# A change to a kernel

A Trainium2 kernel in raw Bass. Each change is traced through the code before it is run; then its result is given, and at the end why.

## The inputs

From the reference program:

~~~python
kernel_name = 'mk_gnn_ffn_d1_gnn_r8_dd4e93'
~~~

The reference program's inputs, by name, type and shape:

~~~text
x: float32 [6250, 256]
src: int32 [100000]
dst: int32 [100000]
edge_weight: float32 [100000]
L0_gnn_W1: float32 [256, 256]
L0_gnn_b1: float32 [256]
L0_gnn_W2: float32 [256, 256]
L0_gnn_b2: float32 [256]
L0_gnn_gamma: float32 [256]
L0_gnn_beta: float32 [256]
L0_ffn_gate_w: float32 [256, 8]
L0_ffn_gate_b: float32 [8]
L0_ffn_W1: float32 [8, 256, 512]
L0_ffn_b1: float32 [8, 512]
L0_ffn_W2: float32 [8, 512, 256]
L0_ffn_b2: float32 [8, 256]
~~~

## The kernel

This version passes the check below. Parts that the changes do not touch are left out, as marked.

~~~python
from contextlib import ExitStack, contextmanager
import concourse.bass as bass
from concourse import mybir
F32 = mybir.dt.float32
I32 = mybir.dt.int32
BF16 = mybir.dt.bfloat16
ALU = mybir.AluOpType
ACT = mybir.ActivationFunctionType
AX_X = mybir.AxisListType.X
P = 128
CH = 7
GT = 14
OH = 8
WIN = 448
DG = 16
BG = 4
RW = 256
HALO = 48
MAXIN = 40
DQ = 7
KEY = 8192
ASLOTS = 7
SLOTS = (5, 6)
LOOPED = 26
XSLOTS = 8
XLEAD = 6
SLACK = 80
SCALED = 4
HOTS = 3
LN_EPS = 1e-05
BN_EPS = 1e-05
class Chain:
    def __init__(self, eng, sem):
        self.eng, self.sem, self.n, self.steps = eng, sem, 0, 0
    def __call__(self, ins):
        ins.then_inc(self.sem, 1)
        self.n, self.steps = self.n + 1, self.steps + 1
        self.eng.wait_ge(self.sem, self.n)
    @contextmanager
    def loop(self, count, steps):
        base, before = self.n, self.steps
        with self.eng.Fori(0, count) as i:
            self.n = i * steps + base
            yield i
            assert self.steps - before == steps, (self.steps - before, steps)
        self.n = base + steps * count
def gnn_ffn(nc, x, src, dst, edge_weight, g_W1, g_b1, g_W2, g_b2, g_gamma, g_beta,
            gate_w, gate_b, e_W1, e_b1, e_W2, e_b2, out):
    N, D = x.shape
    E = src.shape[0]
    NX, _, H = e_W1.shape
    KC = D // P
    HC = H // P
    NT = -(-N // P)
    TAIL = N - (NT - 1) * P
    NP = NT * P
    NCH = NT // CH
    ET = -(-E // (P * 2 * GT)) * 2 * GT
    NG = ET // GT
    RB = -(-(ET + 2 * GT) // P)
    EC = RB * P
    EFULL = E // P // P
    EROWS = E // P - EFULL * P
    EREST = E - (EFULL * P + EROWS) * P
    NW = NP // WIN
    FT = (2 * N + NX * (P - 1)) // P
    assert NT == NCH * CH and NP == NW * WIN and EFULL == RB - 1 and ET % (2 * OH) == 0 and KC == 2
    NB = DG // BG
    DT = DG * GT
    DR = DT * P // RW
    BW = BG * P
    CELLS = NB * NP * BW
    UNITS = NB * NT
    PACE = GT * P * N // E
    GG = NG - DG
    assert NG % (2 * DQ) == 0 and DQ * GT * P <= 2 * GT * D + 2 * GT * P + ASLOTS * BG * P
    RH = HALO + RW + HALO
    HW = RW // 2
# ... lines 79 to 81 left out
    pairs = nc.dram_tensor("pair_weights", (CELLS + DT * P, 1), F32, kind="Internal").ap()
    y_tab = [nc.dram_tensor(f"conv{n}_rows", (NP, D), F32, kind="Internal").ap() for n in range(2)]
    rows_x = nc.dram_tensor("rows_for_experts", (NP + P, D + 4), F32, kind="Internal").ap()
    with ExitStack() as ctx:
        def sb(name, cols, dt=F32):
            return ctx.enter_context(nc.sbuf_tensor(name, [P, cols], dt))
        def sem(name):
            return ctx.enter_context(nc.semaphore(name))
        X = sb("X", NT * D)
        ACC = sb("ACC", KC * NP)
        arena = sb("arena", NX * (KC * H + HC * D))
        acc = ACC[:, :].rearrange("p (c n) -> p c n", c=KC)
        edge_row = [arena[:, n * EC:(n + 1) * EC] for n in range(8)]
        src_row, dst_row, w_row = edge_row[0].bitcast(I32), edge_row[1].bitcast(I32), edge_row[2]
        src_rowf, dst_rowf = edge_row[3], edge_row[4]
        dst_lo, dst_hi, dint = edge_row[5], edge_row[6], edge_row[7].bitcast(I32)
        at = 2 * GT * D
        G = arena[:, 0:at]
        S = arena[:, at:at + 2 * GT * P]
        eqw = arena[:, at:at + 8 * RW]
        wsum = arena[:, at + 8 * RW:at + 9 * RW]
        cell, hop = [arena[:, at + (9 + n) * RW:at + (9 + n) * RW + DT] for n in range(2)]
        assert 11 * RW <= 2 * GT * P
        at += 2 * GT * P
        A_in = arena[:, at:at + ASLOTS * BW]
        early_at = [A_in] + [G[:, h * GT * D:(h + 1) * GT * D] for h in range(2)]
        assert GT * D == ASLOTS * BW
        rows_at = at + ASLOTS * BW
        XS = arena[:, rows_at:rows_at + max(SLOTS) * D]
        assert rows_at + max(SLOTS) * D <= NX * (KC * H + HC * D)
        src_h, dst_h, w_h, key_h = [arena[:, rows_at + n * RH:rows_at + (n + 1) * RH] for n in range(4)]
        src_h, dst_h = src_h.bitcast(I32), dst_h.bitcast(I32)
        rows_at += 4 * RH
        cell_at, spare_at = [arena[:, rows_at + n * DT:rows_at + (n + 1) * DT] for n in range(2)]
        assert rows_at + 2 * DT <= NX * (KC * H + HC * D)
        LO = arena[:, at:at + 2 * OH * P]
        at += 2 * OH * P
        HI = arena[:, at:at + 2 * OH * NT]
        w1s = arena[:, 0:4 * KC * H]
        w2e = arena[:, NX * KC * H:NX * (KC * H + HC * D)]
        at = 0
        def early(cols, dt=F32):
            nonlocal at
            n = cols if dt == F32 else cols // 2
            at += n
            return ACC[:, at - n:at].bitcast(dt) if dt != F32 else ACC[:, at - n:at]
        lob = arena[:, 0:DQ * GT * P].bitcast(BF16)
        iota_b = early(GT * P, BF16)
        lo_b, second = early(EC, BF16), early(EC, BF16)
# ... lines 131 to 145 left out
        def late(cols, dt=F32):
            nonlocal at
            n = -(-cols // 2) if dt == BF16 else cols
            at += n
            a = ACC[:, at - n:at]
            return a if dt == F32 else a.bitcast(dt)[:, 0:cols]
        DX = D + 4
        T8 = NT * NX
        XN = late(2 * CH * DX)
# ... lines 155 to 182 left out
        ident, before, ones, not_pad = [sb(n, P) for n in ("ident", "before", "ones", "not_pad")]
        zeros = sb("zeros", D)
# ... lines 185 to 210 left out
        psum = ctx.enter_context(nc.psum_tensor("psum", [P, 8, 512], F32))
        def bank(b, cols, n=1):
            return psum[:, b:b + n, :].rearrange("p b f -> p (b f)")[:, 0:cols]
# ... lines 214 to 223 left out
        var_set, sd_set, sc_set = sem("var_set"), sem("sd_set"), sem("sc_set")
        lob_ready, deg_summed, deg_spread, deg_turned = [sem(n) for n in ("lob_ready", "deg_summed", "deg_spread", "deg_turned")]
        moments_set, y_ready, y0_act, y0_dve = [sem(n) for n in ("moments_set", "y_ready", "y0_act", "y0_dve")]
# ... lines 227 to 232 left out
        unit_ready, blank = sem("unit_ready"), sem("blank")
        early_in = [sem(f"early_in{n}") for n in range(3)]
        dense_used, dense_added = sem("dense_used"), sem("dense_added")
# ... lines 236 to 251 left out
        xn_ready, choice_set, choice_in = sem("xn_ready"), sem("choice_set"), sem("choice_in")
        xn_stored = [sem(f"xn_stored{n}") for n in range(2)]
        total_set, iota7_set = sem("total_set"), sem("iota7_set")
        hot_ready, hot_used, slots_done = sem("hot_ready"), sem("hot_used"), sem("slots_done")
        hot_at, hot_place, hot_tile = sem("hot_at"), sem("hot_place"), sem("hot_tile")
        slots_set, row_weights, yb_ready = [
            sem(n) for n in ("slots_set", "row_weights", "yb_ready")]
        may_add = sem("may_add")
        added_out = [sem(f"added_out{n}") for n in range(4)]
        xs_in = [sem(f"xs_in{n}") for n in range(XSLOTS // 2)]
        w1_in = [sem(f"w1_in{n}") for n in range(4)]
        f_turned, f_copied, h_done, h_act, o_done, ys_ready = [sem(n) for n in ("f_turned", "f_copied", "h_done", "h_act", "o_done", "ys_ready")]
        LOADS = 9
        ROW_LOADS = 8
        BEFORE = (63, 0)
        assert BEFORE[0] % ASLOTS == 0 and NT % ASLOTS == 0 and (UNITS - BEFORE[0]) % ASLOTS == 0
        SETS = -(-NT // 4)
        MORE = (3, 4)
        assert all(2 * m % SLOTS[n] == 0 for n, m in enumerate(SLOTS)) and LOOPED % 2 == 0
        TURN_LAG = 3
        def region(q):
            return (q - BEFORE[0] // ASLOTS + 1) % 3
        def units_of(layer):
            n, plan = BEFORE[layer], []
            for g in range(GG):
                m = min(SLOTS[layer] if g < LOOPED else MORE[layer], UNITS - n) if g < GG - 1 else UNITS - n
                plan.append((n, m))
                n += m
            return plan
        def finished(g):
            return NT if g == NG else max(0, min(NT, (PACE * g - SLACK) // P))
        def blocks_under(t):
            g = next(g for g in range(NG + 1) if finished(g) > t)
            under = [d for d in range(min(g, DG)) if PACE * d + SLACK + P > P * t]
            return under[-1] // BG + 1 if under else 0
        def finish_of(layer):
            plan = units_of(layer)
# ... lines 289 to 307 left out
        FINISH = [finish_of(layer) for layer in range(2)]
        SLOT_CH = [(NCH + 1) // 2, NCH // 2]
        FFN_TURNS = (FT - 2) // XSLOTS
        Y_DVE = 4
        def sliding(row, at, n, step, width):
            a = row[:, at:at + 1]
            return bass.AP(a.tensor, a.offset, [a.ap[0], [step, n], [1, width]])
        def by_eights(eng, step):
            for j in range(XSLOTS):
                step(j, j)
            with eng.Fori(1, FFN_TURNS) as i:
                for u in range(XSLOTS):
                    step(i * XSLOTS + u, u)
            for j in range(XSLOTS * FFN_TURNS, FT):
                step(j, j % XSLOTS)
        def slot(n):
            return ring[:, n * D:(n + 1) * D]
        def turned(j):
            return bank((0, 1, 3, 4, 5, 6, 7)[j], D)
        def hot_parts(c):
            rows = slice(c * CH, (c + 1) * CH)
            at = hot_hi[c % HOTS].rearrange("p (n t) -> p n t", t=CH)
            node = hot_node[c % HOTS].rearrange("p (t k n) -> p t k n", t=CH, k=2)
            return rows, at, node
        def rows_of(table, c, tiles=CH):
            return table[bass.ds(c * (CH * P), tiles * P), :].rearrange("(t p) d -> p t d", p=P)
        def tile3(ap, n=CH):
            return ap.rearrange("p (t d) -> p t d", t=n)
        with nc.Block() as block:
            @block.sync
            def _(sp):
# ... lines 339 to 357 left out
                def load_x():
                    for c in range(NCH):
                        if c < NCH - 1:
                            sp.dma_start(tile3(X[:, c * CH * D:(c + 1) * CH * D]), rows_of(x, c)).then_inc(ld_x[c], 16)
                        else:
                            t0 = (NT - 1) * D
                            sp.dma_start(tile3(X[:, c * CH * D:t0], CH - 1), rows_of(x, c, CH - 1)).then_inc(ld_x[c], 16)
                            sp.dma_start(X[0:TAIL, t0:t0 + D], x[(NT - 1) * P:N, :]).then_inc(ld_x[c], 16)
                for b in range(NB):
                    if b == 1:
                        load_x()
                    sp.dma_start(pairs[b * NP * BW:(b + 1) * NP * BW, :].rearrange("(p r c) o -> p r (c o)", p=P, c=D),
                                 zeros[:, :].unsqueeze(1).broadcast_to([P, NP * BW // (P * D), D])).then_inc(filled[b], 16)
                sp.dma_start(rows_x[NP:NP + P, 0:D], zeros[:, :]).then_inc(spare_zeroed, 16)
                sp.dma_start(rows_x[NP:NP + P, D:DX], zeros[:, 0:DX - D]).then_inc(spare_zeroed, 16)
                sp.wait_ge(flag_set, 1)
                general = sp.value_load(flag_i[0:1, 0:1], min_val=0, max_val=1)
                def load_early():
                    for q in range(BEFORE[0] // ASLOTS):
                        n = q * ASLOTS
                        if n % NT == 0:
                            sp.wait_ge(paired[n // NT], 16 * BG * GT)
                        if q >= 3:
                            sp.wait_ge(dense_used, (q - 2) * ASLOTS)
                        sp.dma_start(early_at[region(q)].rearrange("p (u c) -> p u c", c=BW),
                                     pairs[n * P * BW:(n + ASLOTS) * P * BW, :].rearrange("(u p c) o -> p u (c o)", p=P, c=BW)
                                     ).then_inc(early_in[region(q)], 16)
                def load_pairs(layer):
                    for n in range(BEFORE[layer], UNITS):
# ... lines 387 to 390 left out
                        if q >= SLOTS[layer]:
                            sp.wait_ge(dense_used, m - SLOTS[layer] + 1)
                        else:
                            sp.wait_ge(dense_used, UNITS if layer else n - ASLOTS + 1)
                        sp.dma_start(A_in[:, u * BW:(u + 1) * BW],
                                     pairs[n * P * BW:(n + 1) * P * BW, :].rearrange("(p c) o -> p (c o)", c=BW)
                                     ).then_inc(a_in[u], 16)
                for c in range(NCH):
                    sp.wait_ge(y0_dve, Y_DVE * (c + 1))
                    sp.wait_ge(y0_act, (CH - Y_DVE) * (c + 1))
                    sp.dma_start(rows_of(y_tab[0], c), tile3(X[:, c * CH * D:(c + 1) * CH * D])).then_inc(y_stored[c % 2], 16)
                with sp.If(general == 0):
# ... lines 403 to 407 left out
                with sp.If(general == 0):
                    load_pairs(1)
                    sp.wait_ge(dense_used, 2 * UNITS)
                sp.wait_ge(self_turned, 2 * NT)
                for n in range(2):
                    sp.wait_ge(y_stored[n], 32 * SLOT_CH[n])
                load_x()
                sp.dma_start(X[TAIL:P, (NT - 1) * D:NT * D], zeros[TAIL:P, :]).then_inc(ld_x[NCH - 1], 16)
                sp.wait_ge(agg_done, 2)
                for e in range(NX):
# ... lines 418 to 432 left out
                def first_weights(n):
                    e = sp.value_load(texp_i[0:1, n:n + 1], min_val=0, max_val=NX - 1)
                    if n >= 4:
                        sp.wait_ge(h_done, n - 3)
                    sp.dma_start(w1s[:, n % 4 * KC * H:(n % 4 + 1) * KC * H].rearrange("p (c h) -> p c h", c=KC),
                                 e_W1[bass.ds(e, 1), :, :].rearrange("e (c p) h -> p (e c) h", p=P)).then_inc(w1_in[n % 4], 16)
# ... lines 439 to 446 left out
            def _(pool):
# ... lines 448 to 471 left out
                def take_turn(sem_turn, n, at=0):
                    pool.wait_ge(sem_turn, n)
                    g.tensor_tensor(turns[:, at:at + 1], zeros[:, 0:1], zeros[:, 1:2], ALU.add).then_inc(sem_turn, 1)
                pool.sem_inc(gen_turn, 1)
                pool.wait_ge(pads_set, 5)
# ... lines 477 to 489 left out
                for layer in range(2):
                    for n in range(2):
                        pool.wait_ge(y_stored[n], 16 * SLOT_CH[n] * (layer + 1))
                    with pool.If(general == 0):
                        for k in range(GG):
                            if k >= 2:
                                pool.wait_ge(summed, GG * layer + k - 1)
                            elif layer == 0:
                                pool.wait_ge(dense_used, BEFORE[0] - (2 - k) * ASLOTS)
                            for j in range(GT):
                                n, t = k % 2 * GT + j, (DG + k) * GT + j
# ... lines 501 to 549 left out
                def gather(n):
                    u = n % XSLOTS
                    if n >= XSLOTS:
                        pool.wait_ge(f_turned, n - XSLOTS + 1)
                        pool.wait_ge(row_weights, (n - XSLOTS) * 3 + 2)
                    pool.indirect_dma_start(xs[:, u * DX:(u + 1) * DX], None, rows_x,
                                            bass.IndirectOffsetOnAxis(slot_i[:, n:n + 1], 0)).then_inc(xs_in[u // 2], 16)
                def scatter_add(n):
                    u = n % 4
                    pool.wait_ge(ys_ready, n + 1)
                    if n >= 4:
                        other = pool.value_load(gate_i[0:1, n:n + 1], min_val=0, max_val=16)
                    for earlier in range(max(0, n - 3), n):
                        pool.wait_ge(added_out[earlier % 4], 16 if earlier < 4 else other + 16 * (earlier // 4))
                    if n > 4:
                        pool.sem_inc(may_add, 1)
                    pool.indirect_dma_start(out, bass.IndirectOffsetOnAxis(slot_i[:, n:n + 1], 0),
                                            ys[:, u * D:(u + 1) * D], None, bounds_check=N - 1, oob_is_err=False,
                                            compute_op=ALU.add).then_inc(added_out[u], 16)
# ... lines 569 to 577 left out
            def _(act):
# ... lines 579 to 606 left out
                for c in range(NCH):
                    for j in range(Y_DVE, CH):
                        t = CH * c + j
                        a.activation(X[:, t * D:(t + 1) * D], X[:, t * D:(t + 1) * D], ACT.Identity,
                                     bias=nb[:, t:t + 1], scale=sc[:, t:t + 1]).then_inc(y0_act, 1)
                def rows_ready(layer, i):
                    t = FINISH[layer][0][i]
                    act.wait_ge(lin_used, NT * layer + i + 1)
                    if layer == 0:
                        if i == 0:
                            for n in range(2):
                                act.wait_ge(y_stored[n], 16 * SLOT_CH[n])
                        a.activation(X[:, t * D:(t + 1) * D], tmp[:, (i % 2) * D:(i % 2 + 1) * D], ACT.Relu,
                                     scale=dinv[:, t:t + 1]).then_inc(y_ready, 1)
                    else:
                        if i == 0:
                            act.wait_ge(shift_set, 1)
                        if i >= 2:
                            act.wait_ge(sq_used, i - 1)
                        a.activation(ln[:, (i % 2) * D:(i % 2 + 1) * D].rearrange("p (c n) -> p c n", c=KC),
                                     acc[:, :, t * P:(t + 1) * P], ACT.Square).then_inc(sq_ready, 1)
                def stage_rows(layer, n):
                    b, t = divmod(n, NT)
                    q = n - BEFORE[layer]
                    u = q % SLOTS[layer]
                    uses = len(range(u, UNITS - BEFORE[0], SLOTS[0])) if layer and u < SLOTS[0] else 0
                    act.wait_ge(a_in[u], 16 * (uses + q // SLOTS[layer] + 1))
                    if t == 0:
                        act.wait_ge(blank, NB * layer + b)
                    a.activation(XS[:, u * D:(u + 1) * D], X[:, t * D:(t + 1) * D], ACT.Copy).then_inc(unit_ready, 1)
                act.wait_ge(y0_dve, Y_DVE * NCH)
                general = act.value_load(flag_i[0:1, 0:1], min_val=0, max_val=1)
                for layer in range(2):
                    with act.If(general == 0):
                        for n in range(units_of(layer)[0][1]):
                            stage_rows(layer, BEFORE[layer] + n)
                        for k in range(GG):
                            for i in FINISH[layer][1][k]:
                                rows_ready(layer, i)
                            if k + 1 < GG:
                                first_unit, units = units_of(layer)[k + 1]
                                for n in range(first_unit, first_unit + units):
                                    stage_rows(layer, n)
                        for i in range(NT - len(FINISH[layer][2]), NT):
                            rows_ready(layer, i)
                    with act.Else():
                        for i in range(NT):
                            rows_ready(layer, i)
                def norm_x(c):
                    act.wait_ge(ld_x[c], 80 if c == NCH - 1 else 32)
                    if c >= 2:
                        act.wait_ge(lb_used, c - 1)
                    for j in range(CH):
                        q = c * CH + j
                        a.activation(slot(c % 2 * CH + j), X[:, q * D:(q + 1) * D], ACT.Identity,
                                     bias=nmr[:, q:q + 1], scale=rstd[:, q:q + 1]).then_inc(ln_ready, 1)
                def copy_turned(c):
                    for j in range(CH):
                        q = c * CH + j
                        act.wait_ge(n_turned, q + 1)
                        a.activation(acc[:, :, q * P:(q + 1) * P], turned(j).rearrange("p (c n) -> p c n", c=KC),
                                     ACT.Copy).then_inc(n_copied, 1)
                act.wait_ge(agg_done, 2)
                norm_x(0)
# ... lines 671 to 688 left out
                def expert_rows(c):
                    if c >= 2:
                        act.wait_ge(xn_stored[c % 2], 16 * (c // 2))
                    for j in range(CH):
                        n, t = (c % 2) * CH + j, CH * c + j
                        a.activation(XN[:, n * DX:n * DX + D], X[:, t * D:(t + 1) * D], ACT.Identity,
                                     bias=nmr[:, t:t + 1], scale=rstd[:, t:t + 1]).then_inc(xn_ready, 1)
                def places(c):
                    _, at, node = hot_parts(c)
                    act.wait_ge(hot_at, c + 1)
                    a.activation(node[:, :, 0], at.rearrange("p n t -> p t n"), ACT.Copy,
                                 scale=place[:, 0:1]).then_inc(hot_place, 1)
# ... lines 701 to 706 left out
                def gelu(j, slot):
                    e = act.value_load(texp_i[0:1, bass.ds(j, 1)], min_val=0, max_val=NX - 1)
                    act.wait_ge(h_done, j + 1)
                    if not isinstance(j, int) or j >= 1:
                        act.wait_ge(o_done, j)
                    for c in range(HC):
                        ins = a.activation(hT[:, slot * H + c * P:slot * H + (c + 1) * P],
                                           psum[:, 2 + slot, c * P:(c + 1) * P], ACT.Gelu,
                                           bias=b1e[:, bass.ds(e * HC + c, 1)])
                    ins.then_inc(h_act, 1)
                def ffn_step(j, u):
                    if not isinstance(j, int) or j + 1 < FT:
                        gelu(j + 1, (u + 1) % 2)
                    act.wait_ge(yb_ready, j + 1)
                    y = u % 4
                    if not isinstance(j, int):
                        act.wait_ge(added_out[y], (j - y) * 4)
                    elif j >= 4:
                        act.wait_ge(added_out[y], j // 4 * 16)
                    a.activation(ys[:, y * D:(y + 1) * D], yb[:, (u % 2) * D:(u % 2 + 1) * D], ACT.Copy,
                                 scale=wcol[:, y:y + 1]).then_inc(ys_ready, 1)
# ... lines 728 to 731 left out
            def _(dve):
# ... lines 733 to 738 left out
                v.memset(X[:, (NT - 1) * D:NT * D], 0.0).then_inc(pads_set, 1)
                v.memset(zeros[:, :], 0.0).then_inc(pads_set, 1)
                v.memset(src_h[:, 0:HALO], -1).then_inc(pads_set, 1)
                v.memset(dst_h[:, 0:HALO], -1).then_inc(pads_set, 1)
# ... lines 743 to 789 left out
                SPAN = HALO + HW
# ... lines 791 to 794 left out
                def by_half(ap, h):
                    return ap.rearrange("p (r h) -> p h r", h=2)[:, h]
# ... lines 797 to 897 left out
                chain(v.tensor_scalar(mask[:, :], deg[:, :], 0.0, None, ALU.is_gt))
                v.tensor_scalar(deg[:, :], deg[:, :], 1e-30, None, ALU.max).then_inc(var_set, 1)
                dve.wait_ge(sd_set, 2)
                v.reciprocal(nb[:, :], rstd[:, :])
# ... lines 902 to 913 left out
                def take_self(layer, n, t, b):
                    dve.wait_ge(self_turned, NT * layer + n + 1)
                    v.tensor_copy(acc[:, :, t * P:(t + 1) * P],
                                  bank(b + n % 2, D).rearrange("p (c n) -> p c n", c=KC)).then_inc(self_added, 1)
# ... lines 918 to 941 left out
                def add_square(i):
                    dve.wait_ge(sq_ready, i + 1)
                    sq = ln[:, (i % 2) * D:(i % 2 + 1) * D]
                    if i == 0:
                        v.tensor_copy(sq_sum, sq).then_inc(sq_used, 1)
                    else:
                        dve.wait_ge(sq_used, i)
                        v.tensor_tensor(sq_sum, sq_sum, sq, ALU.add).then_inc(sq_used, 1)
                def set_shift(chain):
                    t = FINISH[1][0][0]
                    rows = acc[:, :, t * P:(t + 1) * P]
                    dve.wait_ge(first_mean, 1)
                    chain(v.tensor_scalar(shift_b[:, :], bank(4 + (NT + 1) % 2, D), 1.0 / P, None, ALU.mult))
                    v.tensor_tensor(b2_shifted[:, :], b2g[:, :], shift_b[:, :], ALU.subtract)
                    chain(v.tensor_tensor(rows, rows, shift_b[:, :].rearrange("p (c n) -> p c n", c=KC), ALU.subtract))
                    v.tensor_copy(z_sum.rearrange("p (c n) -> p c n", c=KC), rows).then_inc(z_added, 1)
                    v.tensor_copy(dscr[:, :], zeros[:, 0:1]).then_inc(shift_set, 1)
                def finish_rest(layer, first, chain):
                    for i in range(first, NT):
                        if layer == 1 and i == 1:
                            set_shift(chain)
                        finish(layer, i)
                    if layer == 0:
                        for i in range(NT - TURN_LAG, NT):
                            take_self(1, i, FINISH[0][0][i], 6)
                    else:
                        add_square(NT - 1)
                def aggregate(layer):
# ... lines 970 to 978 left out
                    with dve.If(general == 0):
                        def build(k):
                            for j in range(GT):
                                n, t = k % 2 * GT + j, (DG + k) * GT + j
                                v.tensor_scalar(S[:, n * P:(n + 1) * P], iota[:, 0:P], dst_rel[:, t:t + 1],
                                                wT[:, t:t + 1], ALU.is_equal, ALU.mult).then_inc(s_ready, 1)
                        def base_of(k):
                            return dve.value_load(base_i[0:1, k:k + 1], min_val=0, max_val=NP - P)
                        def add_block(b):
                            for k in range(BG):
                                n = DG * layer + b * BG + k
                                at = base_of(b * BG + k)
                                if k == 0:
                                    dve.wait_ge(dense_used, UNITS * layer + (b + 1) * NT)
                                dve.wait_ge(added, GG * layer + so_far[0])
                                dve.wait_ge(dense_added, n)
                                a = acc[:, :, bass.ds(at, P)]
                                v.tensor_tensor(a, a, psum[:, 6:8, k * P:(k + 1) * P], ALU.add).then_inc(dense_added, 1)
                            dve.wait_ge(dense_added, DG * layer + (b + 1) * BG)
                            v.memset(psum[:, 6:8, :], 0.0).then_inc(blank, 1)
                            so_far[1] += BG
                        def add_group(k):
                            at = base_of(DG + k)
                            dve.wait_ge(summed, GG * layer + k + 1)
                            dve.wait_ge(added, GG * layer + k)
                            dve.wait_ge(dense_added, DG * layer + so_far[1])
                            a = acc[:, :, bass.ds(at, P)]
                            v.tensor_tensor(a, a, psum[:, 2 * (k % 2):2 * (k % 2) + 2, 0:P], ALU.add).then_inc(added, 1)
                            so_far[0] += 1
# ... lines 1008 to 1048 left out
                chain(v.tensor_scalar(scale_b[:, :], scale_b[:, :], 0.0, BN_EPS, ALU.max, ALU.add))
                v.tensor_copy(dscr[:, :], zeros[:, 0:1]).then_inc(var_set, 1)
                dve.wait_ge(sd_set, 3)
                chain(v.reciprocal(scale_b[:, :], sd_b))
# ... lines 1053 to 1085 left out
                def by_tile(ap):
                    return ap[:, :].rearrange("p (t e) -> p t e", e=NX)
                def per_tile(ap):
                    return ap[:, :].unsqueeze(2).broadcast_to([P, NT, NX])
                def per_expert(ap):
                    return ap[:, :].unsqueeze(1).broadcast_to([P, NT, NX])
                def tt(o, i0, i1, op):
                    chain(v.tensor_tensor(o, i0, i1, op))
# ... lines 1094 to 1106 left out
                for sel, cw in ((sel1, cw1), (sel2, cw2)):
# ... lines 1108 to 1116 left out
                    if sel is sel1:
                        chain(v.scalar_tensor_tensor(out=prob[:, :], in0=sel1[:, :], scalar=-2.0, in1=prob[:, :],
                                                     op0=ALU.mult, op1=ALU.add))
                v.tensor_copy(dscr[:, :], zeros[:, 0:1]).then_inc(choice_set, 1)
                chain(v.memset(valid[:, :], 1.0))
                chain(v.tensor_scalar(valid[:, NT - 1:NT], not_pad[:, 0:1], 1.0, None, ALU.add))
# ... lines 1123 to 1138 left out
                tt(capx[:, :], endx[:, :], cap[:, :], ALU.subtract)
                v.tensor_copy(dscr[:, :], zeros[:, 0:1]).then_inc(choice_set, 1)
                tt(then[:, :], now[:, :], bank(4, T8), ALU.subtract)
                tt(then[:, :], then[:, :], bank(3, T8), ALU.add)
# ... lines 1143 to 1182 left out
                def expert_of(j):
                    return dve.value_load(texp_i[0:1, bass.ds(j, 1)], min_val=0, max_val=NX - 1)
# ... lines 1185 to 1199 left out
                def ffn_step(j, u):
                    static = isinstance(j, int)
                    if not static or j + 2 < FT:
                        take_in(j + 2, (u + 2) % XSLOTS)
                    e = expert_of(j)
                    dve.wait_ge(o_done, j + 2)
                    if not static or j >= 2:
                        dve.wait_ge(ys_ready, j - 1)
                    v.tensor_tensor(yb[:, (u % 2) * D:(u % 2 + 1) * D], bank(4 + u % 2, D),
                                    b2e[:, bass.ds(e * D, D)], ALU.add).then_inc(yb_ready, 1)
# ... lines 1210 to 1213 left out
            def _(pe):
# ... lines 1215 to 1217 left out
                def turn_edges(n, rows):
                    for b in range(RB):
                        ins = m.transpose(bank(2 * n, EC, 2)[:, b * P:(b + 1) * P], rows[:, b * P:(b + 1) * P], ident[:, :])
                    ins.then_inc(edges_turned, 1)
# ... lines 1222 to 1238 left out
                pe.wait_ge(ld_const, 16 * 10)
                m.transpose(bank(6, NX * HC), b1rows[0:NX * HC, 0:P], ident[0:NX * HC, 0:NX * HC]).then_inc(b1_turned, 1)
                with pe.If(general == 0):
                    with pe.Fori(0, NG // (2 * DQ)) as i:
# ... lines 1243 to 1253 left out
                    m.transpose(bank(0, P)[0:2 * NG, :], deg_cols, ident[:, :])
                    m.transpose(bank(1, P)[0:2 * NG, :], tile_f[:, :], ident[:, :]).then_inc(deg_turned, 1)
                    pe.wait_ge(deg_spread, 1)
                    m.matmul(bank(7, NT), deg_rows[0:2 * NG, :], tile_is[0:2 * NG, :], start=True,
                             stop=True).then_inc(deg_done, 1)
                with pe.Else():
# ... lines 1260 to 1268 left out
                    m.matmul(bank(7, NT), ident[:, :], zeros[:, 0:NT], start=False, stop=True,
                             skip_group_check=True).then_inc(deg_done, 1)
                def turn_self(layer, n, t, b):
                    pe.wait_ge(y_ready, n + 1)
                    if n >= 2:
                        pe.wait_ge(self_added, NT * layer + n - 1)
                    for k in range(KC):
                        ins = m.transpose(bank(b + n % 2, D)[:, k * P:(k + 1) * P],
                                          X[:, t * D + k * P:t * D + (k + 1) * P], ident[:, :])
                    ins.then_inc(self_turned, 1)
                def linear(layer, i):
                    t, n, W = FINISH[layer][0][i], NT * layer + i, (W1g, W2g)[layer]
                    if n >= 2:
                        pe.wait_ge(lin_used, n - 1)
                    if layer == 1 and i == 1:
                        pe.wait_ge(shift_set, 1)
                    for k in range(KC):
                        ins = m.matmul(bank(4 + n % 2, D), acc[:, k, t * P:(t + 1) * P], W[:, k * D:(k + 1) * D],
                                       start=(k == 0), stop=(k == KC - 1))
                    ins.then_inc(lin_done, 1)
                    if layer == 0 and i >= TURN_LAG:
                        turn_self(1, i - TURN_LAG, FINISH[0][0][i - TURN_LAG], 6)
                def mean_of_first():
                    t = FINISH[1][0][0]
                    pe.wait_ge(lin_used, NT + 1)
                    m.matmul(bank(4 + (NT + 1) % 2, D).rearrange("p (c n) -> p c n", c=KC), ones[:, :],
                             acc[:, :, t * P:(t + 1) * P], start=True, stop=True).then_inc(first_mean, 1)
                def linear_rest(layer, first):
                    for i in range(first, NT):
                        if layer == 1 and i == 1:
                            mean_of_first()
                        linear(layer, i)
                    if layer == 0:
                        for i in range(NT - TURN_LAG, NT):
                            turn_self(1, i, FINISH[0][0][i], 6)
                def aggregate(layer):
                    pe.wait_ge(sc_set, 1)
                    def turn_set(n):
                        if n >= 3:
                            pe.wait_ge(self_added, 4 * (n - 2))
                        for t in range(4 * n, min(4 * n + 4, NT)):
                            c, j = divmod(t, CH)
                            pe.wait_ge(y0_dve, Y_DVE * c + min(j + 1, Y_DVE))
                            pe.wait_ge(y0_act, (CH - Y_DVE) * c + max(j + 1 - Y_DVE, 0))
                            for k in range(KC):
                                ins = m.transpose(bank(t // 2 % 6, 2 * D)[:, t % 2 * D + k * P:t % 2 * D + (k + 1) * P],
                                                  X[:, t * D + k * P:t * D + (k + 1) * P], ident[:, :])
                        ins.then_inc(self_turned, min(4, NT - 4 * n))
                    with pe.If(general == 0):
                        def unit(n, table):
                            b, t = divmod(n, NT)
                            if t == 0 and b:
                                pe.wait_ge(blank, b)
                            for c in range(KC):
                                ins = m.matmul(bank(6 + c, BW), X[:, t * D + c * P:t * D + (c + 1) * P], table,
                                               start=(t == 0), stop=(t == NT - 1), skip_group_check=True)
                            return ins
                        def dense(u, ready):
                            pe.wait_ge(unit_ready, ready)
                            for c in range(KC):
                                ins = m.matmul(bank(6 + c, BW), XS[:, u * D + c * P:u * D + (c + 1) * P],
                                               A_in[:, u * BW:(u + 1) * BW], start=False, stop=False, skip_group_check=True)
                            ins.then_inc(dense_used, 1)
                        if layer == 0:
                            for n in range(3):
                                turn_set(n)
                            sets, batches = 3, BEFORE[0] // ASLOTS
                            for q in range(batches):
                                pe.wait_ge(early_in[region(q)], q // 3 * 16 + 16)
                                for u in range(ASLOTS):
                                    ins = unit(q * ASLOTS + u, early_at[region(q)][:, u * BW:(u + 1) * BW])
                                    if q == batches - 1:
                                        ins.then_inc(dense_used, 1)
                                    elif u == ASLOTS - 1:
                                        ins.then_inc(dense_used, ASLOTS)
                                    if u % 3 == 2 and sets < SETS:
                                        turn_set(sets)
                                        sets += 1
                        pe.wait_ge(self_added, NT * (layer + 1))
                        staged = UNITS - BEFORE[0] if layer else 0
                        def group(turn, h, units, first, mine):
                            static = isinstance(turn, int)
                            if not static or layer or turn:
                                pe.wait_ge(added, turn * 2 + (GG * layer + h - 1))
                            for j in range(GT):
                                n = h * GT + j
                                if j % (GT // 2) == 0:
                                    pe.wait_ge(s_ready, turn * (2 * GT) + (GG * GT * layer + n + GT // 2))
                                if j % 2 == 0:
                                    pe.wait_ge(gathered[n // 2], turn * 32 + 32 * (GG // 2 * layer + 1))
                                for c in range(KC):
                                    ins = m.matmul(bank(2 * h + c, P), G[:, n * D + c * P:n * D + (c + 1) * P],
                                                   S[:, n * P:(n + 1) * P], start=(j == 0), stop=(j == GT - 1))
                                if j == GT - 1:
                                    ins.then_inc(summed, 1)
                                for d in range(units * j // GT, units * (j + 1) // GT):
                                    q = first + d if static else h * units + d
                                    dense(q % SLOTS[layer], staged + q + 1 if static else turn * (2 * units) + (staged + q + 1))
                                if static:
                                    mine(2 * turn + h, j)
                        def linears(k, j):
                            if layer == 1 and k and j == 2 and 0 in FINISH[1][1][k - 1]:
                                mean_of_first()
                            if j % 3 == 2 and j // 3 < len(FINISH[layer][1][k]):
                                i = FINISH[layer][1][k][j // 3]
                                blocks = NB if layer == 0 else blocks_under(FINISH[1][0][i])
                                if layer == 0:
                                    pe.wait_ge(blank, NB)
                                else:
                                    pe.wait_ge(dense_added, DG + BG * blocks)
                                linear(layer, i)
                        if layer == 1:
                            for c in range(KC):
                                for h in range(2):
                                    m.matmul(bank(6 + c, BW)[:, h * D:(h + 1) * D], ident[:, :], zeros[:, :], start=(h == 0),
                                             stop=True, skip_group_check=True)
                        if layer == 0:
                            for h in range(2):
                                group(0, h, SLOTS[0], h * SLOTS[0], linears)
                        with pe.Fori(1 - layer, LOOPED // 2) as i:
                            for h in range(2):
                                group(i, h, SLOTS[layer], 0, None)
                        for k in range(LOOPED, GG):
                            first_unit, units = units_of(layer)[k]
                            group(k // 2, k % 2, units, first_unit - BEFORE[layer], linears)
                        pe.wait_ge(added, GG * (layer + 1))
                        pe.wait_ge(dense_added, DG * (layer + 1))
                        linear_rest(layer, NT - len(FINISH[layer][2]))
                    with pe.Else():
                        if layer == 0:
                            for n in range(SETS):
                                turn_set(n)
                        pe.wait_ge(self_added, NT * (layer + 1))
                        with pe.Fori(0, ET) as i:
                            pe.wait_ge(gen_gathered, i * 16 + (16 * ET * layer + 16))
                            for w in range(NW):
# ... lines 1405 to 1414 left out
                acc_sum, acc_sq = bank(6, D), bank(7, D)
                def add_up(total, lhs, rhs, first=False, last=False):
                    return m.matmul(total.rearrange("p (c n) -> p c n", c=KC), lhs[:, :], rhs,
                                    start=first, stop=last, skip_group_check=True)
                def by_half(ap):
                    return ap.rearrange("p (c n) -> p c n", c=KC)
# ... lines 1421 to 1427 left out
                def turn_normed(c, j):
                    q = c * CH + j
                    pe.wait_ge(n_ready, q + 1)
                    if c:
                        pe.wait_ge(n_copied, q - CH + 1)
                    for k in range(KC):
                        ins = m.transpose(turned(j)[:, k * P:(k + 1) * P], acc[:, k, q * P:(q + 1) * P], ident[:, :])
                    ins.then_inc(n_turned, 1)
                def gate(q):
                    pe.wait_ge(n_copied, q + 1)
                    for k in range(KC):
                        m.matmul(bank(2, T8)[:, q * NX:(q + 1) * NX], acc[:, k, q * P:(q + 1) * P],
                                 gw[:, k * NX:(k + 1) * NX], start=(k == 0), stop=(k == KC - 1))
                for c in range(NCH):
                    lag = 2 if c == NCH - 1 else CH
                    for j in range(CH + lag):
                        if j < CH:
                            turn_normed(c, j)
                        if j >= lag:
                            gate(c * CH + j - lag)
                m.matmul(bank(3, 8), ident[:, :], zeros[:, 0:8], start=True, stop=True).then_inc(logit_done, 1)
                pe.wait_ge(member_set, 1)
                m.matmul(bank(3, T8), before[:, :], prob[:, :], start=True, stop=True)
                m.matmul(bank(4, T8), ones[:, :], prob[:, :], start=True, stop=True).then_inc(rank_done, 1)
                for c in range(2 * NCH):
# ... lines 1453 to 1460 left out
                    ins.then_inc(hot_used, 1)
                m.matmul(bank(3, 8), ident[:, :], zeros[:, 0:8], start=True, stop=True).then_inc(slots_done, 1)
                pe.wait_ge(b1_turned, 2)
                pe.wait_ge(ld_exp, 16 * NX)
                def expert_of(j):
                    return pe.value_load(texp_i[0:1, bass.ds(j, 1)], min_val=0, max_val=NX - 1)
                def turn_x(j, u, turn_of_pair):
                    if u % 2 == 0:
                        pe.wait_ge(xs_in[u // 2], turn_of_pair)
                    for k in range(KC):
                        ins = m.transpose(bank(u % 2, D)[:, k * P:(k + 1) * P],
                                          xs[:, u * DX + k * P:u * DX + (k + 1) * P], ident[:, :])
                    ins.then_inc(f_turned, 1)
                def hidden(j, s, s4):
                    pe.wait_ge(w1_in[s4], j // 4 * 16 + 16 if isinstance(j, int) else (j - s4) * 4 + 16)
                    pe.wait_ge(f_copied, j + 1)
                    for c in range(HC):
                        for k in range(KC):
                            ins = m.matmul(psum[:, 2 + s, c * P:(c + 1) * P],
                                           w1s[:, s4 * KC * H + k * H + c * P:s4 * KC * H + k * H + (c + 1) * P],
                                           xsT[:, s * D + k * P:s * D + (k + 1) * P], start=(k == 0), stop=(k == KC - 1))
                    ins.then_inc(h_done, 1)
                def output(j, s, e):
                    pe.wait_ge(h_act, j + 1)
                    for c in range(HC):
                        ins = m.matmul(bank(4 + s, D), hT[:, s * H + c * P:s * H + (c + 1) * P],
                                       w2e[:, bass.ds(e * (HC * D) + c * D, D)], start=(c == 0), stop=(c == HC - 1))
                    ins.then_inc(o_done, 1)
# ... lines 1489 to 1491 left out
                def ffn_step(j, u):
                    static = isinstance(j, int)
                    e = expert_of(j)
                    if not static or j + 2 < FT:
                        into = (u + 2) % XSLOTS
                        turn_x(j + 2, into, (j + 2) // XSLOTS * 32 + 16 * min(2, FT - j - 2) if static else
                               (j - u) * (32 // XSLOTS) + 32 * ((u + 2) // XSLOTS + 1))
                    if not static or j + 1 < FT:
                        hidden(j + 1, (u + 1) % 2, (u + 1) % 4)
                    if not static or j >= 2:
                        pe.wait_ge(yb_ready, j - 1)
                    output(j, u % 2, e)
                by_eights(pe, ffn_step)
_INS = ['x', 'src', 'dst', 'edge_weight', 'L0_gnn_W1', 'L0_gnn_b1', 'L0_gnn_W2', 'L0_gnn_b2', 'L0_gnn_gamma',
        'L0_gnn_beta', 'L0_ffn_gate_w', 'L0_ffn_gate_b', 'L0_ffn_W1', 'L0_ffn_b1', 'L0_ffn_W2', 'L0_ffn_b2']
_OUTS = [((6250, 256), 'float32')]
def kernel(**inputs):
# ... lines 1509 to 1514 left out
    for name in _INS:
        a = _np.ascontiguousarray(inputs[name])
        arrays[f"in_{name}_dram"] = a
        args.append(nc.dram_tensor(f"in_{name}_dram", a.shape, _mybir.dt.from_np(a.dtype), kind="ExternalInput").ap())
    for i, (shape, dtype) in enumerate(_OUTS):
        dt = _mybir.dt.from_np(_np.dtype(dtype))
        args.append(nc.dram_tensor(f"out_{i}_dram", shape, dt, kind="ExternalOutput").ap())
# ... lines 1522 to 1525 left out
~~~

## The check

Each version is built for the chip and then run in the instruction-level simulator with its race detector on. The run must end, and the outputs must be finite and agree with the reference within bounds. A version can fail by a data race, a semaphore race, a deadlock, NaN or inf, wrong values, a read of memory that it has not written, or a refusal by the build. The simulator fills memory that was never written with NaN and refuses most reads of bytes that still belong to an earlier tile.

## Change 1, to the kernel above

~~~diff
--- before.py
+++ after.py
@@ -107,8 +107,8 @@
         early_at = [A_in] + [G[:, h * GT * D:(h + 1) * GT * D] for h in range(2)]
         assert GT * D == ASLOTS * BW
         rows_at = at + ASLOTS * BW
-        XS = arena[:, rows_at:rows_at + max(SLOTS) * D]
-        assert rows_at + max(SLOTS) * D <= NX * (KC * H + HC * D)
+        XS = arena[:, rows_at:rows_at + ASLOTS * D]
+        assert rows_at + ASLOTS * D <= NX * (KC * H + HC * D)
         src_h, dst_h, w_h, key_h = [arena[:, rows_at + n * RH:rows_at + (n + 1) * RH] for n in range(4)]
         src_h, dst_h = src_h.bitcast(I32), dst_h.bitcast(I32)
         rows_at += 4 * RH
@@ -264,7 +264,7 @@
         LOADS = 9
         ROW_LOADS = 8
         BEFORE = (63, 0)
-        assert BEFORE[0] % ASLOTS == 0 and NT % ASLOTS == 0 and (UNITS - BEFORE[0]) % ASLOTS == 0
+        assert BEFORE[0] % (3 * ASLOTS) == 0 and NT % ASLOTS == 0 and (UNITS - BEFORE[0]) % ASLOTS == 0
         SETS = -(-NT // 4)
         MORE = (3, 4)
         assert all(2 * m % SLOTS[n] == 0 for n, m in enumerate(SLOTS)) and LOOPED % 2 == 0
@@ -628,6 +628,14 @@
                 def stage_rows(layer, n):
                     b, t = divmod(n, NT)
                     q = n - BEFORE[layer]
+                    if q < 0:
+                        u = n % ASLOTS
+                        if n >= ASLOTS:
+                            act.wait_ge(dense_used, n - ASLOTS + 1)
+                        if t == 0 and b:
+                            act.wait_ge(blank, b)
+                        a.activation(XS[:, u * D:(u + 1) * D], X[:, t * D:(t + 1) * D], ACT.Copy).then_inc(unit_ready, 1)
+                        return
                     u = q % SLOTS[layer]
                     uses = len(range(u, UNITS - BEFORE[0], SLOTS[0])) if layer and u < SLOTS[0] else 0
                     act.wait_ge(a_in[u], 16 * (uses + q // SLOTS[layer] + 1))
@@ -635,11 +643,12 @@
                         act.wait_ge(blank, NB * layer + b)
                     a.activation(XS[:, u * D:(u + 1) * D], X[:, t * D:(t + 1) * D], ACT.Copy).then_inc(unit_ready, 1)
                 act.wait_ge(y0_dve, Y_DVE * NCH)
+                act.wait_ge(y0_act, (CH - Y_DVE) * NCH)
                 general = act.value_load(flag_i[0:1, 0:1], min_val=0, max_val=1)
                 for layer in range(2):
                     with act.If(general == 0):
-                        for n in range(units_of(layer)[0][1]):
-                            stage_rows(layer, BEFORE[layer] + n)
+                        for n in range(BEFORE[layer] + units_of(layer)[0][1]):
+                            stage_rows(layer, n)
                         for k in range(GG):
                             for i in FINISH[layer][1][k]:
                                 rows_ready(layer, i)
@@ -1315,37 +1324,28 @@
                                                   X[:, t * D + k * P:t * D + (k + 1) * P], ident[:, :])
                         ins.then_inc(self_turned, min(4, NT - 4 * n))
                     with pe.If(general == 0):
-                        def unit(n, table):
-                            b, t = divmod(n, NT)
-                            if t == 0 and b:
-                                pe.wait_ge(blank, b)
-                            for c in range(KC):
-                                ins = m.matmul(bank(6 + c, BW), X[:, t * D + c * P:t * D + (c + 1) * P], table,
-                                               start=(t == 0), stop=(t == NT - 1), skip_group_check=True)
-                            return ins
-                        def dense(u, ready):
+                        def dense(u, ready, tables=A_in):
                             pe.wait_ge(unit_ready, ready)
                             for c in range(KC):
                                 ins = m.matmul(bank(6 + c, BW), XS[:, u * D + c * P:u * D + (c + 1) * P],
-                                               A_in[:, u * BW:(u + 1) * BW], start=False, stop=False, skip_group_check=True)
+                                               tables[:, u * BW:(u + 1) * BW], start=False, stop=False, skip_group_check=True)
                             ins.then_inc(dense_used, 1)
+                        def blank_sums():
+                            for c in range(KC):
+                                for h in range(2):
+                                    m.matmul(bank(6 + c, BW)[:, h * D:(h + 1) * D], ident[:, :], zeros[:, :], start=(h == 0),
+                                             stop=True, skip_group_check=True)
                         if layer == 0:
-                            for n in range(3):
+                            for n in range(SETS):
                                 turn_set(n)
-                            sets, batches = 3, BEFORE[0] // ASLOTS
-                            for q in range(batches):
-                                pe.wait_ge(early_in[region(q)], q // 3 * 16 + 16)
-                                for u in range(ASLOTS):
-                                    ins = unit(q * ASLOTS + u, early_at[region(q)][:, u * BW:(u + 1) * BW])
-                                    if q == batches - 1:
-                                        ins.then_inc(dense_used, 1)
-                                    elif u == ASLOTS - 1:
-                                        ins.then_inc(dense_used, ASLOTS)
-                                    if u % 3 == 2 and sets < SETS:
-                                        turn_set(sets)
-                                        sets += 1
+                            blank_sums()
+                            with pe.Fori(0, BEFORE[0] // (3 * ASLOTS)) as i:
+                                for r in range(3):
+                                    pe.wait_ge(early_in[region(r)], i * 16 + 16)
+                                    for u in range(ASLOTS):
+                                        dense(u, i * (3 * ASLOTS) + (r * ASLOTS + u + 1), early_at[region(r)])
                         pe.wait_ge(self_added, NT * (layer + 1))
-                        staged = UNITS - BEFORE[0] if layer else 0
+                        staged = UNITS if layer else BEFORE[0]
                         def group(turn, h, units, first, mine):
                             static = isinstance(turn, int)
                             if not static or layer or turn:
@@ -1378,10 +1378,7 @@
                                     pe.wait_ge(dense_added, DG + BG * blocks)
                                 linear(layer, i)
                         if layer == 1:
-                            for c in range(KC):
-                                for h in range(2):
-                                    m.matmul(bank(6 + c, BW)[:, h * D:(h + 1) * D], ident[:, :], zeros[:, :], start=(h == 0),
-                                             stop=True, skip_group_check=True)
+                            blank_sums()
                         if layer == 0:
                             for h in range(2):
                                 group(0, h, SLOTS[0], h * SLOTS[0], linears)
~~~

### Trace

1. Hunks in order.
 - `XS` grows from `max(SLOTS) * D` to `ASLOTS * D` columns, with its assert.
 - The `BEFORE[0]` assert now asks for a multiple of `3 * ASLOTS`.
 - `stage_rows` gains a `q < 0` branch: slot `n % ASLOTS`, waits on `dense_used` and `blank`, an increment of `unit_ready`.
 - ACT gains `act.wait_ge(y0_act, ...)`, and its first staging loop runs over `BEFORE + first units`.
 - PE loses `unit()`. `dense` takes `tables`, `blank_sums` is named and also called in layer 0, all `SETS` are turned first, and the early batches become a `Fori`. `staged` changes.
 - The layer 1 blanking calls `blank_sums()`.

2. Constants. N=6250 and D=256 give NT=49, NP=6272, NCH=7. NB=4, UNITS=196, BW=512. 63 % 21 = 0, so the new assert holds. `XS` is 7*256=1792 columns. `src_h` to `key_h` take 4*352=1408 and `cell_at`, `spare_at` 224 each, so they end at 1856. That end is already asserted to lie within the arena, so the new assert holds too.

3. Removed waits. PE no longer executes `pe.wait_ge(blank, b)` in `unit`; `start=(t == 0)` goes as well. The wait on `early_in` remains. The blank wait moves to ACT: at n=49, t=0 and b=1, `act.wait_ge(blank, b)` runs before the activation that makes `unit_ready` 50, and PE's `dense` for unit 49 waits for 50. The order through ACT is complete.

4. Early `Fori` counts. `region(q) = (q - 8) % 3` gives 1, 2, 0 for q=0, 1, 2, with period 3.
 - i=0: `early_in` 16, ready values 1..21.
 - i=1: 32, ready 22..42.
 - i=2: 48, ready 43..63.
 The old wait `q // 3 * 16 + 16` gives the same. SP's load q=3 waits for `dense_used` 7, which unit 6 now supplies one increment at a time; q=8 waits for 42, the end of batch 5, same region. Reuse of the tables is guarded.

5. Staging ring. n=0..6 write slots 0..6 freely. n=7 waits for `dense_used` 1, so unit 0 has read slot 0. n=30 (slot 2) waits for 24, so unit 23 is done. n=62 (slot 6) waits for 56, so unit 55 is done. `dense_used` is attached to the last matmul, and matmuls complete in program order, so both have finished reading.

6. Does the change from 7 slots to 5 reuse a live slot? n=63 uses slot 0, last held by unit 56. ACT waits for `a_in[0]`, whose load waits for `dense_used >= n - ASLOTS + 1` = 57. n=67 uses slot 4, held by unit 60, and the load waits for 61. From q=5 the load waits on `m - SLOTS[layer] + 1`; `m` is set in unprinted lines, unchanged. Batch 8 sits in region 0, which is `A_in`, and the same waits cover it.

7. `unit_ready` totals. Layer 0 stages 63 + 133 = 196. The first group waits for `staged + q + 1` = 64, the first unit after the early ones. In layer 1 `staged` = 196, first wait 197. `BEFORE[1]` is 0, so `q < 0` never occurs there and the first loop stages units 0..5. The looped form adds `turn * (2 * units)` as before. Only ACT increments this semaphore in the printed lines.

8. PSUM state. `blank_sums` in layer 0: per bank 6 and 7, h=0 with start clears the bank's bits and writes columns 0..255; h=1 without start finds clear bits and overwrites 256..511. All bits are set over zeros. `dense` with `start=False` then accumulates. After a block DVE runs `v.memset(psum[:, 6:8, :], 0.0)`; by the Trainium skill's PSUM page engine writes leave the bits alone, so block 1 accumulates onto zero. The lost `start=(t == 0)` is replaced correctly.

9. Could `blank_sums` hit an earlier reader of banks 6 or 7 (`b1_turned`, `deg_done`), now that it precedes the `early_in` wait? PE first waits for `sc_set`, then `turn_set` needs every `y0_dve` and `y0_act`, and `turn_set(12)` needs `self_added` 40, so DVE and ACT have passed their y0 work. The reader of the b1 transpose is in unprinted lines; a reader before y0 on either engine is ordered. No printed line puts one later.

10. Deadlock through turning first? `turn_set(n)` waits for `4 * (n - 2)`: n=3 needs 4, n=12 needs 40. Banks `t // 2 % 6` repeat every three sets, matching. The `Else` path turns all sets in just this manner. The DVE copies of layer 0 are in the unprinted part of `aggregate`; formerly ten further sets were turned during the first batches, before unit 49, so no block sum can have been demanded before them. ACT meanwhile stages seven units and waits for `dense_used` 1, which needs PE only. SP's early load depends on `paired`, and Pool's first gather waits for 49, reached by unit 48. DVE's block 0 also waits for 49. No cycle appears.

11. Is X complete when staged? Tiles 4..6 of each chunk are written by ACT itself. The skill does not let queue order stand for completion in a same-engine read after write. `act.wait_ge(y0_act, (CH - Y_DVE) * NCH)` = 21 closes that, and `y0_dve` 28 covers the rest. Later X writes in `rows_ready(0, i)` follow `pe.wait_ge(blank, NB)` in `linears`, hence all staging.

12. XS aliases. Slots 0..4 cover columns 0..1279: `src_h`, `dst_h`, `w_h` and part of `key_h`. Slots 5 and 6 cover 1280..1791: the rest of `key_h`, `cell_at` (1408..1631) and part of `spare_at`. Formerly layer 0 staging stopped at 1280 and followed `paired[0]` and `paired[1]` through the loads. Now it starts after y0, possibly with pair scatters in flight. Do those scatters read these bytes? The offsets' tensor is in unprinted lines. `cell_at` and `spare_at` are fp32 views with no int32 bitcast, unlike `src_h`, which suggests inputs to DVE arithmetic. The window helpers `by_half` and `SPAN` stand before the degree and y0 code in the DVE body. If every reader is DVE work there, `y0_dve` 28 orders it. This remains open rather than closed.

13. Operand legality. The activation copies SBUF to SBUF; matmul operands are fp32 SBUF with 512 columns, one bank. `dense` takes views of `G` or `A_in`, all of 3584 columns. `tables=A_in` is bound when defined. Register expressions in waits have the same form as in `group`.

14. Weighing. All counts, ring waits and accumulation bits agree. The riskiest access is the early ACT write of slots 5 and 6 over `cell_at` and `spare_at`; the line that should order it is `act.wait_ge(y0_dve, Y_DVE * NCH)`. Were the scatters to read those bytes, a data race would come first. No printed line shows that, so the forecast is a pass with that reservation.

Verdict before the run: it passes the check (chance of passing: 68 in 100).

### Result

The version passed the check. It also gave the right result on a Trainium2 chip.

## Why change 1 passed

A near version failed with a data race:

~~~text
RaceCondition: Single-core race (core 0)
READ(X) without proper synchronization with prior op WRITE(X) which is Activation instruction #112, but this READ is only synchronized with Activation instructions through #111.
Prior Instruction I-9611 : ACT Activation wait:S[sc_set]>=1 out=[dt.float32@X_set+1024:[[12544, 128], [1, 256]]] in=[dt.float32@X_set+1024:[[12544, 128], [1, 256]], dt.float32@nb_set+4:[[49, 128], [1, 1]], dt.float32@sc_set+4:[[49, 128], [1, 1]], 0] func=ActivationFunctionType.Identity  update:S[y0_act]++1
[cut]
~~~

From that version to this one:

~~~diff
--- before.py
+++ after.py
@@ -644,4 +644,5 @@
                     a.activation(XS[:, u * D:(u + 1) * D], X[:, t * D:(t + 1) * D], ACT.Copy).then_inc(unit_ready, 1)
                 act.wait_ge(y0_dve, Y_DVE * NCH)
+                act.wait_ge(y0_act, (CH - Y_DVE) * NCH)
                 general = act.value_load(flag_i[0:1, 0:1], min_val=0, max_val=1)
                 for layer in range(2):
~~~

The weak point is ACT reading rows of `X` that ACT itself normalised. Tiles 4 to 6 of each chunk are written by the activations that increment `y0_act`, and the new branch of `stage_rows` copies them into `XS`. Its first seven copies wait on no `dense_used`, so nothing later stands in for the missing order.

`act.wait_ge(y0_act, (CH - Y_DVE) * NCH)` waits for 3 * 7 = 21, all of ACT's writes. The line above it waits for the 28 DVE tiles.

The near version lacks only that line. Its message names a write at `X_set+1024` with `nb_set+4`: element 1024 is 4 * 256, so tile 4, ACT's first y0 tile, instruction #112. The reader is not named. It is likely the copy for unit 4 in `stage_rows`, which was ordered only through #111.

The message states the rule that a read needs synchronisation with the prior write. That this holds within one engine is inferred from the repair, which only makes ACT wait for its own increments. The Trainium skill's VectorE page measures a stale same-engine read, also for a ScalarE accumulator output used as `scale`.

Before the change, ACT staged only from unit 63. Its `a_in` load waited for `dense_used` 57, which PE reached only after the `y0_act` waits in `turn_set`.

The trace in hindsight. The forecast was right. Step 11 decided it: it asked whether ACT may read its own writes and closed this with the 21 count, the very wait the near version lacks. Recounting the ring waits, the `early_in` values, the 1856 columns and the `unit_ready` totals gives the trace's figures. One clause of step 10 is false: `dense_used` 1 does not need PE only, since PE's first `dense` also needs SP's load through `early_in` and DVE's copies through `self_added` in `turn_set`. The finding of no cycle is unaffected, as neither of those printed waits depends on ACT's eighth staged unit.

Step 14 ranked the `XS` overlay of `cell_at` and `spare_at` as riskiest; the near run points to step 11's read instead. The overlay doubt in step 12 rested on left-out lines and a guess about its readers. The race-checked run settles that for the simulator. Steps 6, 9 and 10 also leaned on left-out lines.

To carry over. When a change moves a read earlier so that it no longer follows another engine's waits, check that the reading engine waits for its own earlier writes of those bytes as well as for the other engines' writes.
